# A change to a kernel

A Trainium2 kernel in raw Bass. Each change is traced through the code before it is run; then its result is given, and at the end why.

## The inputs

The reference program's inputs, by name, type and shape:

~~~text
L0_attn_hidden_states: float32 [1, 4096, 256]
L0_attn_Wq: float32 [256, 256]
L0_attn_bq: float32 [256]
L0_attn_Wk: float32 [256, 256]
L0_attn_bk: float32 [256]
L0_attn_Wv: float32 [256, 256]
L0_attn_bv: float32 [256]
L0_attn_Wo: float32 [256, 256]
L0_attn_bo: float32 [256]
L0_attn_rel_W: float32 [3, 512]
L0_attn_rel_b: float32 [3]
L0_attn_logical_bias: float32 [16, 3]
L0_attn_gate_W: float32 [16, 256]
L0_attn_gate_b: float32 [16]
L0_ffn_Wg: float32 [256, 8]
L0_ffn_W1: float32 [8, 256, 1024]
L0_ffn_b1: float32 [8, 1024]
L0_ffn_W2: float32 [8, 1024, 256]
L0_ffn_b2: float32 [8, 256]
~~~

## The kernel

This version passes the check below. Parts that the changes do not touch are left out, as marked.

~~~python
from contextlib import ExitStack
import concourse.bass as bass
from concourse import mybir
F32 = mybir.dt.float32
F16 = mybir.dt.float16
U32 = mybir.dt.uint32
I32 = mybir.dt.int32
ALU = mybir.AluOpType
ACT = mybir.ActivationFunctionType
AX = mybir.AxisListType
P = 128
S, D, H, HD = 4096, 256, 16, 16
NT = S // P
KC = D // P
PAIRS = H // 2
HH = H // 2
NB, BI = 8, 8
IS = P // 2
PARTS = 4
JU = 512
UNITS = S // JU
SPU = 2 * JU // P
STEPS = 2 * NT
VW = HD + 1
VPAD = H * VW + 15
E, F, TOP = 8, 1024, 2
FT = F // P
TB = 512
BT = TB // P
NBLK = (TOP * S - E) // TB + E
PAD = NT // 2
GT = 4
GROUPS = NT // GT
EPS = 1e-5
EXP_MAX = 43.0
MXU = S // 512
PAIRN = PAIRS * MXU
MX_RING = 3
AHEAD = 16
# ... lines 40 to 47 stand in the diff
def step_ring(jt, slot):
    return START + 4 * jt + 2 * slot + (1 if jt > OUT_AT else 0)
def step_bank(jt, slot):
    return step_ring(jt, slot) % MX_RING
OUT_RING = START + 4 * OUT_AT + 4
OUT_BANK = OUT_RING % MX_RING
def in_chunks(eng, chunk):
    with eng.Fori(0, LOOPS) as turn:
        for n in range(UNROLL):
            chunk(turn * UNROLL + n, n % 2, turn * (UNROLL // 2) + n // 2 + 1, False, n % QR)
    for c in range(LOOPS * UNROLL, NT):
        chunk(c, c % 2, c // 2 + 1, c == NT - 1, c % QR)
def bank_owner(jobs, n, ring=8):
    if n < ring:
        return None
    eng = jobs[n - ring]
    return eng, sum(1 for e in jobs[:n - ring + 1] if e == eng)
def identity_into(nc, pool, t, zeroed, made):
    nc.gpsimd.memset(t, 0.0).then_inc(zeroed, 1)
    pool.wait_ge(zeroed, 1)
    nc.gpsimd.affine_select(out=t, in_=t, compare_op=ALU.not_equal, fill=1.0, base=0,
                            pattern=[[-1, P]], channel_multiplier=1).then_inc(made, 1)
def project_inputs(nc, kst, vp, hidden, wqT, bq, wkT, bk, wvT, bv, relT, rel_b, lbT, gwT, gate_b,
                   q_dram, c_dram, const_dram, dj_dram):
    with ExitStack() as ctx:
        def sb(name, shape, dt=F32):
            return ctx.enter_context(nc.sbuf_tensor("a_" + name, shape, dt))
        def sem(name):
            return ctx.enter_context(nc.semaphore("a_" + name))
        ps = ctx.enter_context(nc.psum_tensor("a_ps", [P, 8, 512], F32))
        x_room = sb("x_room", [P, NT * D])
        x = x_room[:, :].rearrange("p (t d) -> p t d", t=NT)
        rooms = x_room[:, :].bitcast(F16).rearrange("p (m v s) -> p m v s", m=2, v=2)
        own_room = sb("own_room", [P, 2, S], F16)
        xnT = sb("xnT", [P, KC, S])
        stats = sb("stats", [P, NT // 4, 6])
        mv = sb("mv", [P, NT, 2])
        std = sb("std", [P, NT])
        rstd = sb("rstd", [P, NT])
        ident = sb("ident", [P, P])
        wq = sb("wq", [P, 2, KC, D])
        wv = sb("wv", [P, KC, D])
        rel = sb("rel", [P, 2, KC, 3])
        gw = sb("gw", [P, KC, H + 4])
        wdj = sb("wdj", [P, KC, 4])
        bqk = sb("bqk", [P, 4])
        bvb = sb("bvb", [P, D])
        gb = sb("gb", [P, H + 4])
        rb = sb("rb", [P, 3])
        lb = sb("lb", [P, 3, H])
        lbd = sb("lbd", [P, 2, H])
        mb = sb("mb", [P, H])
        dj32 = sb("dj32", [4, 2, 512])
        g = sb("g", [P, NT, H + 4])
        gate = sb("gate", [P, NT, H])
        consts = sb("consts", [P, NT, H + 4])
        chi = sb("chi", [P, 2, NT, H], F16)
        clo = sb("clo", [P, 2, NT, H], F16)
        x_in = [sem(f"x_in{q}") for q in range(4)]
        w_in, zeroed, ident_made, ones_made = (sem(n) for n in ("w_in", "zeroed", "ident_made", "ones_made"))
        dve_step, q_scaled = sem("dve_step"), sem("q_scaled")
        var_done, std_done, xn_done, wts_done = (sem(n) for n in ("var_done", "std_done", "xn_done", "wts_done"))
        pe_job, act_job, dve_job, hi_done = sem("pe_job"), sem("act_job"), sem("dve_job"), sem("hi_done")
        dj_out = [sem("dj_out0"), sem("dj_out1")]
        ez_done, consts_done, c_done = sem("ez_done"), sem("consts_done"), sem("c_done")
        stored = sem("stored")
        k_filled = {2: sem("k_filled2"), 3: sem("k_filled3")}
        kinds = [("T", 0), ("T", 1)]
        for tb in range(8):
            kinds += [("T", 2 * tb + 2), ("T", 2 * tb + 3)] if tb < 7 else []
            kinds += [("QK", 16 + tb)]
        kinds += ([("QK", j) for j in range(24, 32)] + [("QK", j) for j in range(16)] + [("G", j) for j in range(2)]
                  + [("DJ", j) for j in range(8)] + [("V", j) for j in range(16)])
        jobs = ["act" if k == "T" and j % 2 or k == "DJ" else "dve" for k, j in kinds]
        at = {job: n for n, job in enumerate(kinds)}
        qk_order = [j for k, j in kinds if k == "QK"]
        freed = {"act": act_job, "dve": dve_job}
        N_W = 14
        block = ctx.enter_context(nc.Block())
        def act_before(n):
# ... lines 128 to 172 left out
        def _(dve):
# ... lines 174 to 199 left out
            def coefficients():
                dve.wait_ge(ez_done, 1)
                link(nc.vector.tensor_scalar(gate[:, :, :], gate[:, :, :], 1.0, None, ALU.add))
# ... lines 203 to 212 left out
            def job(n):
# ... lines 214 to 217 left out
                if kind == "QK":
# ... lines 219 to 223 left out
                    nc.vector.scalar_tensor_tensor(out=parts_of(m)[:, 1, cols], in0=bank, scalar=bqk[:, m:m + 1],
                                                   in1=parts_of(m)[:, 0, cols], op0=ALU.add,
# ... lines 226 to 230 left out
                if kind == "V":
# ... lines 232 to 234 left out
                    for t in range(2):
                        ins = nc.vector.tensor_tensor(dst[:, t, :, 0:HD],
                                                      bank[:, t * D:t * D + D].rearrange("p (h w) -> p h w", w=HD),
                                                      bvb[:, :].rearrange("p (h w) -> p h w", w=HD), ALU.add)
                    ins.then_inc(dve_job, 1)
                if kind == "G":
                    w = NT // 2 * (H + 4)
                    nc.vector.tensor_tensor(g[:, j * 16:j * 16 + 16, :],
                                            bank[:, 0:w].rearrange("p (t n) -> p t n", n=H + 4),
                                            gb[:, :].unsqueeze(1).broadcast_to([P, 16, H + 4]), ALU.add).then_inc(dve_job, 1)
            done = 0
            for q in range(6):
                if q < 4:
# ... lines 248 to 256 left out
                    nc.vector.tensor_scalar(rstd[:, 8 * q:8 * q + 8], mv[:, 8 * q:8 * q + 8, 1], EPS, None,
                                            ALU.add).then_inc(var_done, 1)
# ... lines 259 to 374 left out
def attend(nc, kst, vp, dj_dram, q_dram, c_dram, const_dram, m_dram, att_dram):
    with ExitStack() as ctx:
# ... lines 377 to 383 left out
        dj = sb("dj", [P, UNITS, 2, JU])
# ... lines 385 to 391 left out
        const = sb("const", [P, 2, 2, 2])
        bound = sb("bound", [P, 2, H])
        dl = sb("dl", [P, 2, 2, JU])
# ... lines 395 to 403 left out
        names = ("zeroed", "ident_made", "eye_made", "cval_zeroed", "ones_made", "att_zeroed",
                 "q_in0", "q_in1", "m_out", "m_in", "dj_in0", "dj_in1", "const_in0", "const_in1", "cval_in0", "cval_in1", "c_made",
                 "scores_ready", "relation_done", "p_ready", "pv_done", "mx_ready", "mx_used", "m_step", "m_neg",
                 "d_ready", "e_ready", "sum_ready", "ln_ready", "r_ready", "hi_ready", "lo_ready",
                 "r_in0", "r_in1",
                 "acc_read", "o_turned", "att_step", "att_made", "att_out", "sp_waited", "pool_waited")
        s = {n: sem(n) for n in names}
        block = ctx.enter_context(nc.Block())
        def waited(sp):
            sp.sem_inc(s["sp_waited"], 1)
# ... lines 414 to 418 left out
        def sp_dj(sp, u):
            sp.dma_start(dj[:, u].rearrange("p n j -> p (n j)"),
                         dj_dram[u].rearrange("(k n) j -> k (n j)", k=2).unsqueeze(1).broadcast_to([2, IS, 2 * JU])).then_inc(s[f"dj_in{min(u // 2, 1)}"], 16)
        def sp_consts(sp, x, par):
            for side in range(2):
                for part in range(3):
                    sp.dma_start(cval[IS * side + part:IS * side + IS:PARTS, par],
                                 c_dram[part // 2].rearrange("(s b) k i x h -> s x (k i) b h", s=2)[side, bass.ds(x, 1)].rearrange(
                                     "o r b h -> (o r) b h")).then_inc(s[f"cval_in{par}"], 16)
                for k in range(2):
                    sp.dma_start(const[IS * k:IS * k + IS, par, side],
                                 const_dram[bass.ds(x, 1)].rearrange("o (s b i) n -> (o s) i b n", s=2, b=NB)[side, :, :, 2 * k:2 * k + 2]
                                 ).then_inc(s[f"const_in{par}"], 16)
            sp.dma_start(bound[:, par],
                         const_dram[bass.ds(x, 1)].rearrange("o p n -> (o p) n")[:, 4:4 + H]).then_inc(s[f"const_in{par}"], 16)
        def sp_r(sp, x, u, side, parts):
            if 0 in parts:
                sp.wait_ge(s["lo_ready"], 16 * x + 2 * u + side + 1)
                waited(sp)
            for part in parts:
                t = rlo if part == 1 else rhi
                sp.dma_start(rst[IS * side + part:IS * side + IS:PARTS, u % 2],
                             t[:, 2 * (u % 2) + side, :]).then_inc(s[f"r_in{u % 2}"], 16)
        def sp_att(sp, c):
            sp.wait_ge(s["att_made"], c + 1)
            waited(sp)
            sp.dma_start(att_dram[bass.ds(c, 1)].rearrange("o p n -> (o p) n"),
                         att[:, :, :].rearrange("p h w -> p (h w)")).then_inc(s["att_out"], 16)
        def sp_m_out(sp, x):
            sp.wait_ge(s["m_neg"], x + 1)
            waited(sp)
            sp.dma_start(m_dram[:, :], m16[:, :]).then_inc(s["m_out"], 16)
        def sp_m_in(sp, x, par):
            sp.wait_ge(s["m_out"], 16 * x + 16)
            waited(sp)
            for side in range(2):
                row = IS * side + PARTS - 1
                sp.dma_start(cval[row:IS * side + IS // 2:PARTS, par],
                             m_dram.rearrange("(s b i) h -> s i b h", s=2, b=NB)[side]).then_inc(s["m_in"], 16)
        @block.sync
        def _(sp):
            sp_q(sp, 0, 0, 0)
            sp.wait_ge(s["cval_zeroed"], 1)
            for x in range(2):
                sp_consts(sp, x, x)
            for u in range(2):
                sp_dj(sp, u)
            sp_q(sp, 1, 1, 1)
            for u in range(2, UNITS):
                sp_dj(sp, u)
            sp.wait_ge(s["att_zeroed"], 1)
            sp.dma_start(att_dram[0], att[:, :, :].rearrange("p h w -> p (h w)")).then_inc(s["att_out"], 16)
            sp.wait_ge(s["ones_made"], 1)
            for side in range(2):
                sp_r(sp, 0, 0, side, range(3))
            sp_m_out(sp, 0)
            sp_m_in(sp, 0, 0)
            def chunk(c, par, nth, last, slot4):
                more = not last and not (isinstance(c, int) and c + 2 >= NT)
                for u in range(UNITS):
                    for step, (side, parts) in enumerate(((0, (0, 1)), (0, (2,)), (1, (0,)), (1, (1, 2)))):
                        if step != 2:
                            sp.wait_ge(s["scores_ready"], STEPS * c + max(SPU * u + 2 * min(step, 2), 1))
                            waited(sp)
                        if u + 1 < UNITS:
                            sp_r(sp, c, u + 1, side, parts)
                        elif not last:
                            sp_r(sp, c + 1, 0, side, parts)
                        if u == M_UNIT and step == 0 and not last:
                            sp_m_out(sp, c + 1)
                        if u == M_UNIT and step == 2 and not last:
                            sp_m_in(sp, c + 1, 1 - par)
                    if u == 1:
                        sp_att(sp, c)
                    if u == 2 and more:
                        sp_q(sp, c + 2, par, (slot4 + 2) % QR)
                    if u + 1 == UNITS and more:
                        sp_consts(sp, c + 2, par)
            in_chunks(sp, chunk)
            sp_att(sp, NT)
            sp.wait_ge(s["att_out"], 16 * NT + 32)
        def pool_c(pool, x, par, nth, half):
            if half == 0:
                pool.wait_ge(s[f"cval_in{par}"], 96 * nth)
                pool.wait_ge(s["m_in"], 32 * (x + 1))
                if not (isinstance(x, int) and x < 2):
                    pool.wait_ge(s["scores_ready"], STEPS * (x - 1))
            nc.gpsimd.tensor_tensor(cm[:, par, half],
# ... lines 507 to 512 stand in the diff
            nc.gpsimd.tensor_tensor(ex[:, g % 2, 0], ex[:, g % 2, 0], ex[:, g % 2, 1], ALU.add).then_inc(s["sum_ready"], 1)
        def pool_parts(pool, x, g):
            u, n = g // 2, 16 * x + g
            pool.wait_ge(s["r_ready"], n + 1)
            if not (isinstance(x, int) and x == 0 and u < 2):
                pool.wait_ge(s[f"r_in{u % 2}"], 96 * (UNITS // 2 * x + u // 2))
            pool.sem_inc(s["pool_waited"], 1)
            slot = 2 * (u % 2) + g % 2
            nc.gpsimd.tensor_copy(rhi[:, slot], ex[:, g % 2, 0]).then_inc(s["hi_ready"], 1)
            pool.wait_ge(s["hi_ready"], n + 1)
            nc.gpsimd.tensor_tensor(rlo[:, slot], ex[:, g % 2, 0], rhi[:, slot], ALU.subtract).then_inc(s["lo_ready"], 1)
        @block.gpsimd
        def _(pool):
            identity_into(nc, pool, ident[:, :], s["zeroed"], s["ident_made"])
            nc.gpsimd.memset(cval[:, :, :, :], 0.0).then_inc(s["cval_zeroed"], 1)
            nc.gpsimd.memset(att[:, :, :], 0.0).then_inc(s["att_zeroed"], 1)
            nc.gpsimd.memset(eye[:, :], 0.0).then_inc(s["eye_made"], 1)
            first_rows = [32 * m + part for m in range(4) for part in range(PARTS) if part < PARTS - 1 or m % 2 == 0]
            for n, row in enumerate(first_rows):
                pool.wait_ge(s["eye_made"], n + 1)
# ... lines 533 to 540 stand in the diff
            def chunk(c, par, nth, last, slot4):
                for turn in range(2 * UNITS):
                    g = turn + R_AHEAD
                    if g < 2 * UNITS:
# ... lines 545 to 550 stand in the diff
                        pool_parts(pool, c, g)
                    elif not last:
                        pool_parts(pool, c + 1, g - 2 * UNITS)
            in_chunks(pool, chunk)
        def act_r_exp(act, x, n):
            g, k = 16 * x + n, n % 2
            act.wait_ge(s["d_ready"], 2 * g + 2)
            if not (isinstance(g, int) and g < 2):
                act.wait_ge(s["lo_ready"], g - 1)
            nc.scalar.activation(ex[:, k].rearrange("p n j -> p (n j)"), dl[:, k].rearrange("p n j -> p (n j)"),
                                 ACT.Exp).then_inc(s["e_ready"], 1)
        def act_r_inv(act, x, n):
            g, k = 16 * x + n, n % 2
            act.wait_ge(s["sum_ready"], g + 1)
            nc.scalar.activation(ex[:, k, 0], ex[:, k, 0], ACT.Ln, bias=1.0).then_inc(s["ln_ready"], 1)
            act.wait_ge(s["ln_ready"], g + 1)
            nc.scalar.activation(ex[:, k, 0], ex[:, k, 0], ACT.Exp, scale=-1.0).then_inc(s["r_ready"], 1)
        @block.scalar
        def _(act):
            nc.scalar.preload_act_table_set("natural_log_exp_and_others")
            for g in range(R_AHEAD):
                act_r_exp(act, 0, g)
                act_r_inv(act, 0, g)
            def chunk(c, par, nth, last, slot4):
                for jt in range(NT):
                    for half in range(2):
                        act.wait_ge(s["scores_ready"], STEPS * c + 2 * jt + half + 1)
                        nc.scalar.activation(pr[:, jt % 2, half, :], sc[:, half].rearrange("p a b -> p (a b)"),
                                             ACT.Exp).then_inc(s["p_ready"], 1)
                    g = jt // 2 + R_AHEAD
                    if g < 2 * UNITS:
                        (act_r_inv if jt % 2 else act_r_exp)(act, c, g)
# ... lines 583 to 596 stand in the diff
                head, part = 2 * (n // MXU) + ab, n % MXU
                nc.vector.tensor_reduce(mxp[:, head, part:part + 1], mx[:, (bank + ab) % MX_RING, :], AX.X,
                                        ALU.max).then_inc(s["mx_used"], 1)
        def dve_m(dve, x, par, nth):
            dve.wait_ge(s["mx_used"], 2 * PAIRN * (x + 1))
            nc.vector.tensor_reduce(mrow[:, :], mxp[:, :, :], AX.X, ALU.max).then_inc(s["m_step"], 1)
# ... lines 603 to 608 stand in the diff
            dve.wait_ge(s["pv_done"], NT * c + NT)
            dve.wait_ge(s["o_turned"], c + 1)
            nc.vector.tensor_copy(oT[:, :, :], acc[:, :, :]).then_inc(s["acc_read"], 1)
        def dve_out(dve, c):
            dve.wait_ge(s["o_turned"], c + 1)
            t = mx[:, OUT_BANK, :].rearrange("p (g w) -> p g w", w=32)
            nc.vector.reciprocal(rl[:, :], t[:, :, HD]).then_inc(s["att_step"], 1)
            dve.wait_ge(s["att_step"], c + 1)
            dve.wait_ge(s["att_out"], 16 * c + 16)
            nc.vector.tensor_tensor(att[:, :, :], t[:, :, 0:HD], rl[:, :].unsqueeze(2).broadcast_to([P, H, HD]),
                                    ALU.mult).then_inc(s["att_made"], 1)
        @block.vector
# ... lines 621 to 638 stand in the diff
                    for slot in range(2):
                        n = 2 * jt + slot + AHEAD
                        if n < PAIRN and not last:
# ... lines 642 to 653 stand in the diff
                            dve_acc(dve, c)
                    if jt == OUT_AT:
                        dve_out(dve, c)
            in_chunks(dve, chunk)
            dve_out(dve, NT)
        def pe_relation(pe, c, par, jt, half):
            u, j0 = jt // 4, jt % 4 * P
            if jt == 0:
                pe.wait_ge(s["c_made"], 2 * c + half + 1)
            if jt % 4 == 0 and half == 0:
                pe.wait_ge(s[f"r_in{u % 2}"], 96 * (UNITS // 2 * c + u // 2 + 1))
            if not (isinstance(c, int) and c == 0 and jt == 0):
                pe.wait_ge(s["p_ready"], STEPS * c + 2 * jt + half - 1)
            for b in range(NB):
                for side in range(2):
                    rows = slice(IS * side, IS * side + IS)
                    out = sc[:, half, side, :].rearrange("p (h i) -> p h i", h=PAIRS)[:, :, b * BI:b * BI + BI]
                    ins = pe.matmul(out, rst[rows, u % 2, b, j0:j0 + P], cm[rows, par, half, b], start=(b == 0), stop=False,
                                    skip_group_check=True)
            return ins
        def pe_products(pe, c, slot4, jt):
            for turn in range(2):
                if turn:
                    pe.wait_ge(s["relation_done"], NT * c + jt + 1)
                for pair in range(PAIRS):
                    for ab in range(2):
                        side, rows = (turn + ab) % 2, slice(64 * ab, 64 * ab + 64)
                        ins = pe.matmul(sc[:, ab, side, pair * IS:pair * IS + IS], kst[rows, pair, jt * P:jt * P + P],
                                        qt[rows, slot4, pair, side * IS:side * IS + IS], start=False,
                                        stop=(pair == PAIRS - 1), skip_group_check=True)
                        if pair == PAIRS - 1 and turn == 1:
                            ins.then_inc(s["scores_ready"], 1)
        def pe_scores(pe, c, par, slot4, jt):
            pe_relation(pe, c, par, jt, 0)
            pe_relation(pe, c, par, jt, 1).then_inc(s["relation_done"], 1)
            pe_products(pe, c, slot4, jt)
        def pe_pair(pe, x, par, nth, slot4, n, bank):
            pair, j0 = n // MXU, n % MXU * 512
            if n == 0:
                pe.wait_ge(s[f"q_in{par}"], 32 * nth)
            for ab in range(2):
                rows = slice(64 * ab, 64 * ab + 64)
                pe.matmul(mx[:, (bank + ab) % MX_RING, :], qt[rows, slot4, pair, :], kst[rows, pair, j0:j0 + 512],
                          start=True, stop=True).then_inc(s["mx_ready"], 1)
        def pe_step_pair(pe, c, par, nth, slot4, jt, slot, last, more):
            n = 2 * jt + slot + AHEAD
            if n < PAIRN and not last or n >= PAIRN and more:
                unit = 2 * PAIRN * c + START + 4 * jt + 2 * slot
                since = step_ring(jt, slot) - OUT_RING
                pe.wait_ge(s["mx_used"], unit if since == 1 else unit - 1)
                if since == 3:
                    pe.wait_ge(s["att_made"], c + 1)
            if n < PAIRN and not last:
                pe_pair(pe, c + 1, 1 - par, nth + par, (slot4 + 1) % QR, n, step_bank(jt, slot))
            elif n >= PAIRN and more:
                pe_pair(pe, c + 2, par, nth + 1, (slot4 + 2) % QR, n - PAIRN, step_bank(jt, slot))
        def pe_pv(pe, c, jt):
            if jt == 0:
                pe.wait_ge(s["acc_read"], c + 1)
            pe.wait_ge(s["p_ready"], STEPS * c + 2 * jt + 2)
            for h in range(H):
                ins = pe.matmul(acc[32 * (h % 4):32 * (h % 4) + 32, h // 4, :], vp[:, jt, VW * h:VW * h + 32],
                                pr[:, jt % 2, h % 2].rearrange("p (a h i) -> p h a i", a=2, h=PAIRS)[:, h // 2],
                                start=(jt == 0 and h < 4), stop=(jt == NT - 1), skip_group_check=True)
            ins.then_inc(s["pv_done"], 1)
        def pe_out(pe, c, used):
            pe.wait_ge(s["mx_used"], used)
            pe.wait_ge(s["acc_read"], c + 1)
            for g in range(4):
                ins = pe.transpose(mx[:, OUT_BANK, g * P:g * P + P], oT[:, g, :], ident[:, :])
            ins.then_inc(s["o_turned"], 1)
        @block.tensor
        def _(pe):
            pe.wait_ge(s["ident_made"], 1)
            for x, count in ((0, PAIRN), (1, AHEAD)):
                for n in range(count):
                    if 2 * PAIRN * x + 2 * n >= MX_RING - 1:
                        pe.wait_ge(s["mx_used"], 2 * PAIRN * x + 2 * n - 1)
                    pe_pair(pe, x, x, 1, x, n, 2 * PAIRN * x + 2 * n)
            pe.wait_ge(s["ones_made"], 1)
            pe_scores(pe, 0, 0, 0, 0)
            def chunk(c, par, nth, last, slot4):
                more = not last and not (isinstance(c, int) and c + 2 >= NT)
                for jt in range(NT):
                    if jt < NT - 1:
                        pe_scores(pe, c, par, slot4, jt + 1)
                    elif not last:
                        pe_scores(pe, c + 1, 1 - par, (slot4 + 1) % QR, 0)
                    pe_step_pair(pe, c, par, nth, slot4, jt, 0, last, more)
                    pe_pv(pe, c, jt)
                    pe_step_pair(pe, c, par, nth, slot4, jt, 1, last, more)
                    if jt == OUT_AT:
                        pe_out(pe, c, 2 * PAIRN * NT if last else 2 * PAIRN * c + START + 4 * jt + 2)
            in_chunks(pe, chunk)
            pe_out(pe, NT, 2 * PAIRN * NT)
def experts(nc, hidden, woT, bo, wg, w1, b1, w2, b2, att_dram, xs_dram, ys_dram, out):
    with ExitStack() as ctx:
# ... lines 751 to 790 left out
        slot = sb("slot", [P, NT, E])
# ... lines 792 to 816 left out
        for par in range(2):
# ... lines 818 to 895 left out
        def _(pool):
# ... lines 897 to 909 left out
            for t in range(0, NT, 4):
                if t % 8 == 0:
                    pool.wait_ge(s[f"h_in{t // 8}"], 16)
                nc.gpsimd.tensor_tensor(x1[:, t:t + 4, :], x1[:, t:t + 4, :],
                                        bob[:, :].unsqueeze(1).broadcast_to([P, 4, D]), ALU.add).then_inc(s["bias_added"], 1)
# ... lines 915 to 937 left out
        def choose(dve, link):
# ... lines 939 to 952 left out
            nc.vector.tensor_tensor(mask[:, :, :], chosen[:, 0], chosen[:, 1], ALU.add).then_inc(s["mask_made"], 1)
            dve.wait_ge(s["exp_done"], 1)
            link(nc.vector.tensor_scalar(diff[:, :], e_diff[:, :], 1.0, None, ALU.add))
# ... lines 956 to 965 left out
            while k < NT:
                link(nc.vector.tensor_tensor(upto[1 - src][:, PAD:, :], upto[src][:, PAD:, :],
                                             upto[src][:, PAD - k:PAD + NT - k, :], ALU.add))
# ... lines 969 to 972 left out
            link(nc.vector.tensor_reduce(nblk[:, :], cmp[:, :, :], AX.X, ALU.add))
            link(nc.vector.tensor_tensor(below[:, :, :], below[:, :, :],
                                         nblk[:, :].unsqueeze(1).broadcast_to([P, E, E]), ALU.mult))
            link(nc.vector.tensor_reduce(first_blk[:, :], below[:, :, :], AX.X, ALU.add))
            link(nc.vector.tensor_tensor(slot[:, :, :], summed[:, PAD - 1:PAD + NT - 1, :], within, ALU.add))
            link(nc.vector.scalar_tensor_tensor(out=slot[:, :, :], in0=first_blk[:, :].unsqueeze(1).broadcast_to([P, NT, E]),
                                                scalar=float(TB), in1=slot[:, :, :], op0=ALU.mult, op1=ALU.add))
            for r in range(TOP):
                link(nc.vector.tensor_tensor(slot_r[:, r], chosen[:, r], slot[:, :, :], ALU.mult))
            for r in range(TOP):
                link(nc.vector.tensor_reduce(pos_f[:, r], slot_r[:, r], AX.X, ALU.add))
# ... lines 984 to 986 left out
            link(nc.vector.tensor_reduce(blk_f[:, :], blk_cmp[:, :, :], AX.X, ALU.add))
            link(nc.vector.tensor_scalar(blk_f[:, :], blk_f[:, :], -1.0, None, ALU.add))
# ... lines 989 to 1001 left out
        def add_bias(dve, b, t):
            par, nth = b % 2, b // 2
            if t == 0:
                dve.wait_ge(s[f"w2_in{par}"], 32 * nth + 32)
                if nth:
                    dve.wait_ge(s[f"y_out{par}"], 16 * nth)
            d = BT * b + t
            dve.wait_ge(s["down_done"], d + 1)
            nc.vector.tensor_tensor(y[:, par, t], ps[:, 4 + d % 2, 0:D], b2b[:, b % 4], ALU.add).then_inc(s["y_done"], 1)
        @block.vector
        def _(dve):
# ... lines 1013 to 1021 left out
            for n, (kind, j) in enumerate(kinds):
                if n == start["XT"]:
# ... lines 1024 to 1030 left out
                    nc.vector.tensor_scalar(rstd[:, :], mv[:, :, 1], EPS, None, ALU.add).then_inc(s["var_done"], 1)
# ... lines 1032 to 1044 left out
                if kind == "O":
                    nc.vector.tensor_tensor(x1[:, 2 * j:2 * j + 2, :], x1[:, 2 * j:2 * j + 2, :],
                                            bank.rearrange("p (t d) -> p t d", t=2), ALU.add).then_inc(s["dve_job"], 1)
# ... lines 1048 to 1067 left out
            for g in range(GROUPS):
                dve.wait_ge(s[f"picked_in{g}"], 16 * TOP * GT)
                for r in range(TOP):
                    if r:
                        dve.wait_ge(s["added"], TOP * GT * g + GT)
                    for t in range(g * GT, g * GT + GT):
                        nc.vector.scalar_tensor_tensor(out=x1[:, t], in0=picked[r][:, t], scalar=pw[:, r, t:t + 1],
                                                       in1=x1[:, t], op0=ALU.mult, op1=ALU.add).then_inc(s["added"], 1)
# ... lines 1076 to 1145 left out
        def _(pe):
            pe.wait_ge(s["w_in"], 16 * N_W)
            pe.wait_ge(s["ident_made"], 1)
            for n, (kind, j) in enumerate(kinds):
# ... lines 1150 to 1155 left out
                if kind in ("AT", "XT"):
# ... lines 1157 to 1159 left out
                    elif j % 4 == 0:
# ... lines 1161 to 1199 left out
def preln_attention_moe_kernel(nc, hidden, wqT, bq, wkT, bk, wvT, bv, woT, bo, relT, rel_b, lbT, gwT, gate_b,
                               wg, w1, b1, w2, b2, out):
    with ExitStack() as ctx:
# ... lines 1203 to 1206 left out
        dj_dram = dram("key_logits", (UNITS, 4, JU))
# ... lines 1208 to 1240 left out
~~~

## The check

Each version is built for the chip and then run in the instruction-level simulator with its race detector on. The run must end, and the outputs must be finite and agree with the reference within bounds. A version can fail by a data race, a semaphore race, a deadlock, NaN or inf, wrong values, a read of memory that it has not written, or a refusal by the build. The simulator fills memory that was never written with NaN and refuses most reads of bytes that still belong to an earlier tile.

## Change 1, to the kernel above

~~~diff
--- before.py
+++ after.py
@@ -40,8 +40,8 @@
 START = 2 * (PAIRN + AHEAD)
 OUT_AT = 1
 M_UNIT = 6
-R_AHEAD, D_AHEAD = 4, 3
-CLAMP_SLOT, ACC_SLOT = 1, 0
+R_AHEAD, D_AHEAD = 4, 2
+ACC_SLOT = 0
 UNROLL, LOOPS = 8, 3
 QR = 4
 C_MAPS = (13, 14)
@@ -507,6 +507,18 @@
                                     cval[:, par, :, half:H:2].unsqueeze(3).broadcast_to([P, NB, PAIRS, BI]),
                                     eye[:, :].unsqueeze(1).unsqueeze(1).broadcast_to([P, NB, PAIRS, BI]),
                                     ALU.mult).then_inc(s["c_made"], 1)
+        def pool_d(pool, x, par, nth, g):
+            u, side = g // 2, g % 2
+            if g == 0:
+                pool.wait_ge(s[f"const_in{par}"], 80 * nth)
+            if isinstance(x, int) and x == 0:
+                pool.wait_ge(s[f"dj_in{min(u // 2, 1)}"], 32 if u < 2 else 16 * (UNITS - 2))
+            if not (isinstance(x, int) and x == 0 and g < 2):
+                pool.wait_ge(s["e_ready"], 16 * x + g - 1)
+                pool.sem_inc(s["pool_waited"], 1)
+            for n in range(2):
+                nc.gpsimd.tensor_scalar(dl[:, side, n], dj[:, u, n], const[:, par, side, n:n + 1], EXP_MAX, ALU.add,
+                                        ALU.min).then_inc(s["d_ready"], 1)
         def pool_sum(pool, x, g):
             n = 16 * x + g
             pool.wait_ge(s["e_ready"], n + 1)
@@ -533,8 +545,11 @@
                 nc.gpsimd.affine_select(out=eye[:, :], in_=eye[:, :], compare_op=ALU.not_equal, fill=1.0,
                                         base=-row, pattern=[[-PARTS, BI]], channel_multiplier=1).then_inc(s["eye_made"], 1)
             pool.wait_ge(s["eye_made"], len(first_rows) + 1)
+            for g in range(D_AHEAD):
+                pool_d(pool, 0, 0, 1, g)
             for g in range(R_AHEAD):
                 pool_sum(pool, 0, g)
+                pool_d(pool, 0, 0, 1, g + D_AHEAD)
                 pool_parts(pool, 0, g)
             for half in range(2):
                 pool_c(pool, 0, 0, 1, half)
@@ -545,6 +560,11 @@
                         pool_sum(pool, c, g)
                     elif not last:
                         pool_sum(pool, c + 1, g - 2 * UNITS)
+                    ahead = g + D_AHEAD
+                    if ahead < 2 * UNITS:
+                        pool_d(pool, c, par, nth, ahead)
+                    elif not last:
+                        pool_d(pool, c + 1, 1 - par, nth + par, ahead - 2 * UNITS)
                     if turn in C_MAPS and not last:
                         pool_c(pool, c + 1, 1 - par, nth + par, C_MAPS.index(turn))
                     if g < 2 * UNITS:
@@ -583,14 +603,6 @@
                     elif not last:
                         (act_r_inv if jt % 2 else act_r_exp)(act, c + 1, g - 2 * UNITS)
             in_chunks(act, chunk)
-        def dve_d(dve, x, par, nth, g, n):
-            u, side = g // 2, g % 2
-            if g == 0 and n == 0:
-                dve.wait_ge(s[f"const_in{par}"], 80 * nth)
-            if n == 0 and not (isinstance(x, int) and x == 0 and g < 2):
-                dve.wait_ge(s["e_ready"], 16 * x + g - 1)
-            nc.vector.tensor_scalar(dl[:, side, n], dj[:, u, n], const[:, par, side, n:n + 1], EXP_MAX, ALU.add,
-                                    ALU.min).then_inc(s["d_ready"], 1)
         def dve_pair(dve, x, n, bank):
             for ab in range(2):
                 dve.wait_ge(s["mx_ready"], 2 * PAIRN * x + 2 * n + ab + 1)
@@ -603,6 +615,7 @@
             dve.wait_ge(s["m_step"], x + 1)
             if not (isinstance(x, int) and x == 0):
                 dve.wait_ge(s["m_in"], 32 * x)
+            dve.wait_ge(s[f"const_in{par}"], 80 * nth)
             nc.vector.scalar_tensor_tensor(out=m16[:, :], in0=mrow[:, :], scalar=-1.0, in1=bound[:, par],
                                            op0=ALU.mult, op1=ALU.subtract).then_inc(s["m_neg"], 1)
         def dve_acc(dve, c):
@@ -621,18 +634,11 @@
         def _(dve):
             nc.vector.memset(oT[:, :, :], 1.0).then_inc(s["acc_read"], 1)
             nc.vector.memset(rst[:, :, :, :], 1.0).then_inc(s["ones_made"], 1)
-            dve.wait_ge(s["dj_in0"], 32)
             for n in range(PAIRN):
-                if n % 2 == 0 and n < 2 * R_AHEAD:
-                    for k in range(2):
-                        dve_d(dve, 0, 0, 1, n // 2, k)
                 dve_pair(dve, 0, n, 2 * n)
             dve_m(dve, 0, 0, 1)
             for n in range(AHEAD):
                 dve_pair(dve, 1, n, 2 * PAIRN + 2 * n)
-            dve.wait_ge(s["dj_in1"], 16 * (UNITS - 2))
-            for n in range(D_AHEAD):
-                dve_d(dve, 0, 0, 1, R_AHEAD + n // 2, n % 2)
             def chunk(c, par, nth, last, slot4):
                 more = not last and not (isinstance(c, int) and c + 2 >= NT)
                 for jt in range(NT):
@@ -642,12 +648,6 @@
                             dve_pair(dve, c + 1, n, step_bank(jt, slot))
                         elif n >= PAIRN and more:
                             dve_pair(dve, c + 2, n - PAIRN, step_bank(jt, slot))
-                        if slot == CLAMP_SLOT:
-                            g, k = R_AHEAD + (jt + D_AHEAD) // 2, (jt + D_AHEAD) % 2
-                            if g < 2 * UNITS:
-                                dve_d(dve, c, par, nth, g, k)
-                            elif not last:
-                                dve_d(dve, c + 1, 1 - par, nth + par, g - 2 * UNITS, k)
                         if n + 1 == PAIRN and not last:
                             dve_m(dve, c + 1, 1 - par, nth + par)
                         if jt == NT - 1 and slot == ACC_SLOT:
~~~

### Trace

1. The diff, hunk by hunk.
- Constants: `D_AHEAD` goes from 3 to 2; `CLAMP_SLOT` is removed.
- New `pool_d`: writes `dl[:, side, n]`, reads `dj[:, u, n]` and `const[:, par, side, n:n+1]`; waits on `const_in`, `dj_in0/1` and `e_ready`; increments `pool_waited` and `d_ready`.
- Pool prologue: `pool_d` for g = 0, 1, then `pool_d(g + 2)` between `pool_sum` and `pool_parts`.
- Pool chunk: `pool_d` with `ahead = g + D_AHEAD`, placed before `pool_c`.
- `dve_d` is removed.
- `dve_m` gains `const_in{par}` at `80 * nth`.
- The Vector prologue and chunk lose their `dve_d` calls and the `dj_in0` and `dj_in1` waits.

2. Legality of the new operands. `dl`, `dj` and `const` come from `sb(...)`, so Pool touches no PSUM, which the Trainium skill's PSUM page forbids to it. `dl[:, side, n]` is [128, 512] fp32, the input has the same shape, and the scalar is a [128, 1] fp32 column beside an immediate. The skill does not list the forms of Pool's `tensor_scalar`. Nothing printed makes this one illegal: add and min are elementwise. No buffer grows.

3. Coverage of `dl`. Each g writes n = 0 and 1 over all 512 columns. The exponential reads `dl[:, k]` with k = n % 2 = g % 2, which is `side`. Both halves are counted by `2 * g + 2`. At g = 0 the value is 2; at g = 15 of chunk c it is 32c + 32; the next chunk's g = 0 needs 32(c+1) + 2. Pool emits 32 increments per chunk, so the counts agree.

4. Can Pool overwrite `dl[:, side]` before the Scalar engine has read it? For chunk x, `pool_d(g)` waits for `e_ready` at 16x + g - 1. Exponential number i leaves the count at i + 1, so this is completion of exponential 16x + g - 2, the previous reader of the same side. For g = 0 of chunk c+1 the value is 16(c+1) - 1, meaning exponential 14 of chunk c, side 0. Only g = 0, 1 of chunk 0 skip the wait, and they are first writes. `.then_inc(s["e_ready"], 1)` on the activation itself closes it.

5. Is `dj` loaded before Pool reads it? The new test is `isinstance(x, int) and x == 0`. Inside the `Fori`, c is an expression, so chunk 0 calls for g = 6..15 carry no `dj` wait. The prologue runs g = 0, 1, then g = 2..5. At g = 0..3, u is 0 or 1, and the wait is `dj_in0` at 32, both DMAs complete. At g = 4, u = 2 and the wait is `dj_in1` at 16 * 6 = 96. Units 2 to 7 all increment `dj_in1`, so that one wait covers every later unit before the loop begins. `dj` is not rewritten in the printed code. The suspicion ends there.

6. Is `const` loaded? Each `sp_consts` makes 2*2 + 1 = 5 DMAs on `const_in`, or 80. `pool_d` at g == 0 waits for 80 * nth. Prologue: 80 on `const_in0`. In chunk c, `ahead` reaches 16 at turn 10 and calls `pool_d(c+1, 1-par, nth+par, 0)`. For c = 0 this is parity 1, nth 1, chunk 1. For c = 1 it is parity 0, nth 2, chunk 2. Both are right.

7. Can the Sync queue overwrite `const[:, par]` while Pool still reads chunk c? `sp_consts(c + 2, par)` comes at u = 7, after `sp_r(sp, c + 1, 0, side, parts)`, which waits for `lo_ready` at 16(c+1) + 1 and + 2. That `lo_ready` needs `r_ready` of chunk c+1, whose exponential follows in-order exponential 15 of chunk c, which waited for `d_ready` 32c + 32. Those increments sit on the `tensor_scalar` instructions that read `const`. The overwrite is therefore ordered by a chain of completion increments.

8. The Vector engine lost its `const_in` wait with `dve_d`. `dve_m` reads `bound[:, par]`, filled under `const_in`. The added `dve.wait_ge(s[f"const_in{par}"], 80 * nth)` restores it: `dve_m(0,0,1)` needs 80 on parity 0; the call for c+1 passes nth+par. The next increments to that semaphore for chunk x come from `sp_consts(x+2)` at the end of SP chunk x; `sp_m_out(x)`, in chunk x-1 or the prologue, already waited for `m_neg`, which follows this wait. No later increment can stand in for an earlier one.

9. Other waits that left the Vector engine: `e_ready` (guarding `dl`, no longer written there), `dj_in0` and `dj_in1`. The remaining Vector reads keep their own guards: `mx_ready` for the ring, `pv_done` and `o_turned` for `acc` and `oT`, `m_in` for `m16`, `att_out` for `att`.

10. Does the prologue deadlock? Pool: d0, d1, sum0 (exponential 0), d2 (`e_ready` 1, already met), parts0 (`r_ready` 1). Scalar: exp0 needs `d_ready` 2, inv0 needs sum0, exp1 needs d1. exp2 needs d2 and `lo_ready` 1, both ahead of sum2. exp3 needs d3 and `lo_ready` 2. d4 needs `dj_in1`; those DMAs are issued before the Sync queue reaches `att_zeroed`, and `cval_zeroed` comes from an early Pool memset. The prologue `sp_q` body is left out. The order proceeds.

11. Does the steady loop deadlock? At turn t, g = t + 4: sum(g) waits for exp g, then d(g+2) waits for that same count, so it adds no new `e_ready` dependency. exp(g+2) also needs parts(g), placed after d(g+2). At turn 10, g = 0 of c+1 needs constants issued at the end of SP chunk c-1, which needed only parts from Pool turns 12 and 13 of chunk c-1. `pool_c` at turns 13 and 14 waits on `m_in`; `dve_m` no longer waits on anything from Pool. No cycle forms.

12. Last trip: at c = 31, `last` is true, so `ahead >= 16` does nothing. Chunk 31 receives g = 0..5 from chunk 30 turns 10..15 and g = 6..15 from its own turns 0..9. All sixteen exist once.

13. Could the cores of Pool be unordered? The Trainium skill's GPSIMD page warns only about reading partitions another core wrote. `pool_d` reads DMA data and writes its own partitions for Scalar, behind semaphores, so the warning does not bite.

14. Weighing: the riskiest new access is Pool's `dj` read in loop chunk 0 without a wait, closed by the `16 * (UNITS - 2)` wait at g = 4 in the prologue. Next is `bound`, closed by the new line in `dve_m`. The forecast is that the version passes; the residual doubt is a builder rule on Pool's `tensor_scalar`.

Verdict before the run: it passes the check (chance of passing: 90 in 100).

### Result

The version passed the check. It also gave the right result on a Trainium2 chip.

## Why change 1 passed

A near version failed with a data race:

~~~text
RaceCondition: Single-core race (core 0)
READ(b_bound) without proper synchronization with prior op WRITE(b_bound) that updates b_const_in0 to 80, but this READ only waited on b_const_in0 >= 0. The prior op is SDMA packets on HWDGE queue of SP (qSPDynamicHW) engines 0,1,2,3,4,5,6,7,8,9,10,11,12,13,14,15 (#125 on engine 0).
Prior Instruction I-1038 :  SP DMACopy out=[dt.float32@b_bound_set:[[32, 128], [1, 16]]] in=[dt.float32@query_consts_set+4:[[20, 128], [1, 16]]] queue=qSPDynamicHW mode=Copy oob_is_err=True cce_op=AluOpType.bypass single_packet=False ant_dge_precooked=True  update:S[b_const_in0]+=16
[cut]
~~~

From that version to this one:

~~~diff
--- before.py
+++ after.py
@@ -616,4 +616,5 @@
             if not (isinstance(x, int) and x == 0):
                 dve.wait_ge(s["m_in"], 32 * x)
+            dve.wait_ge(s[f"const_in{par}"], 80 * nth)
             nc.vector.scalar_tensor_tensor(out=m16[:, :], in0=mrow[:, :], scalar=-1.0, in1=bound[:, par],
                                            op0=ALU.mult, op1=ALU.subtract).then_inc(s["m_neg"], 1)
~~~

The easiest place to break was not Pool's new work but the Vector read of `bound[:, par]` in `dve_m`. `sp_consts` fills `bound` and `const` under one semaphore, five DMAs of 16, so 80 per chunk.

Before the change `dve_d` held `dve.wait_ge(s[f"const_in{par}"], 80 * nth)` at `g == 0 and n == 0`. That wait stood ahead of `dve_m` on the same queue: in the prologue before the pairs, and in a chunk at `jt` 21 against `jt` 23. It therefore covered `bound` as well. Moving the work to `pool_d` takes it to another engine, and in chunk 0, where `dve_m` skips `m_in`, its other waits (`mx_used`, `m_step`) say nothing of these DMAs.

The added line restores it. The near version differs by that line alone, and its message names the gap: `READ(b_bound)` "only waited on b_const_in0 >= 0" while the SP DMA brings the semaphore to 80. The rule comes from that message and the code: a reader that no other wait covers must wait for the DMA's full count. The Trainium skill's DMA page also says that only the full increment shows that all data landed.

The new Pool reads and writes hold by `const_in`, `dj_in0`, `dj_in1` and `e_ready`. The near version on a chip is not run.

The trace in hindsight. The forecast was right. Step 8 decided it: it saw that `bound` lost its cover and that the new line returns it.

Step 11 is false at "which needed only parts from Pool turns 12 and 13": Sync is in order and also waits there on others, such as `scores_ready` up to 64(c-1) + 60 and `att_made`. Its "`dve_m` no longer waits on anything from Pool" is also wrong: no such direct wait was removed (`dve_d` waited on `e_ready`, from Scalar), while the new `const_in` wait depends indirectly on Pool through `lo_ready`. Its "`pool_c` at turns 13 and 14 waits on `m_in`" holds only for turn 13: the waits in `pool_c` stand under `if half == 0:`, and turn 14 passes half 1.

Step 9 lists `oT`, `m16` and `att` under "remaining Vector reads"; all three are Vector outputs.

The result settles step 2's doubt on Pool's `tensor_scalar` and the absence of a hang. Step 10 rested partly on the left-out `sp_q`.

To carry over. When work moves to another engine, check each wait that leaves with it for other buffers filled under the same semaphore and still read by the old engine, as `bound` was beside `const`.
